# A change to a kernel

A Trainium2 kernel in raw Bass. Each change is traced through the code before it is run; then its result is given, and at the end why.

## The inputs

From the reference program:

~~~python
kernel_name = 'mk_vit_tower_d2_tok_img512_r4_e273f9'
~~~

The reference program's inputs, by name, type and shape:

~~~text
x: float32 [128, 2, 104, 104]
L0_tok_gamma: float32 [10, 104, 104]
L0_tok_beta: float32 [10, 104, 104]
L0_tok_W: float32 [128, 10, 8, 8]
L0_tok_b: float32 [128]
L0_attn_positions: float32 [256, 128]
L0_attn_scales: float32 [256]
L0_attn_values: float32 [256, 128]
L0_attn_W_out: float32 [128, 128]
L0_attn_b_out: float32 [128]
L0_ffn_weight: float32 [128, 128]
L1_ffn_router_w: float32 [64, 128]
L1_ffn_bias: float32 [64]
L1_ffn_shared_w_gate: float32 [2, 64, 128]
L1_ffn_shared_w_up: float32 [2, 64, 128]
L1_ffn_shared_w_down: float32 [2, 128, 64]
L1_ffn_w_gate: float32 [64, 64, 128]
L1_ffn_w_up: float32 [64, 64, 128]
L1_ffn_w_down: float32 [64, 128, 64]
~~~

## The kernel

This version passes the check below. Parts that the changes do not touch are left out, as marked.

~~~python
from contextlib import ExitStack
import concourse.bass as bass
from concourse import mybir
ALU = mybir.AluOpType
ACT = mybir.ActivationFunctionType
AX = mybir.AxisListType
F32 = mybir.dt.float32
BF16 = mybir.dt.bfloat16
I32 = mybir.dt.int32
RMAX = bass.bass_isa.ReduceOp.max
B, CH, S, PATCH, HP = 128, 2, 104, 8, 4
NI = S // PATCH
T = NI * NI
D = 128
NCTX = 5
K = CH * PATCH * PATCH
N = B * T
TG = 4
GA = -(-T // TG)
NN = 256
LN_EPS, TOK_EPS = 1e-5, 1e-7
FP8_MAX = 448.0
NPIX = float(2 * NCTX * S * S)
NPAD = NPIX - 2.0 * (S * S + 4 * (S - HP) ** 2)
# ... lines 25 to 30 left out
ZR = NE * CR
# ... lines 32 to 67 left out
def pipeline(eng, first, stop, parts, slots=2, begin=None, end=None):
    longest = max(lag for lag, _ in parts)
    begin = first if begin is None else begin
    end = stop + longest if end is None else end
    stretch(eng, begin, end, first + longest + slots, stop - 1, slots,
            lambda i, u: do_parts(parts, first, stop, slots, slots, i, u))
# ... lines 74 to 108 left out
def tiles_of(g, total=T):
    return min(TG, total - TG * g) if isinstance(g, int) else TG
def build(nc, io):
    def dram(name, shape):
        return nc.dram_tensor(name, shape, F32, kind="Internal").ap()
# ... lines 114 to 117 left out
    gbd = dram("gbd", (2, T * D))
    xed = dram("xed", (ZR + 128, XW))
    out = io["out"].rearrange("b t d -> (b t) d")
    with ExitStack() as ctx:
        def sb(name, shape, dt=F32, c=ctx):
            return c.enter_context(nc.sbuf_tensor(name, shape, dt))
        def sem(name):
            return ctx.enter_context(nc.semaphore(name))
        bank = [ctx.enter_context(nc.psum_tensor(f"bank{i}", [128, 512], F32)) for i in range(4)]
        wide = [ctx.enter_context(nc.psum_tensor(f"wide{i}", [128, 1024], F32)) for i in range(2)]
        ident = sb("ident", [128, 128])
        identb = sb("identb", [128, 128], BF16)
        ones = sb("ones", [128, 128])
        onesb = sb("onesb", [128, 128], BF16)
        before = sb("before", [128, 128])
        beforeb = sb("beforeb", [128, 128], BF16)
        eps_ln = sb("eps_ln", [128, 1])
        tenth = sb("tenth", [128, 1])
        wq = sb("wq", [128, 128], BF16)
        fscale = sb("fscale", [128, 4])
        front(nc, io, sb, bank, wide, dict(
            ident=ident, identb=identb, ones=ones, onesb=onesb, before=before, beforeb=beforeb,
            eps_ln=eps_ln, tenth=tenth, wq=wq, fscale=fscale), h1d, gbd, ytk)
        back(nc, io, sb, sem, bank, wide, dict(
            ident=ident, identb=identb, ones=ones, onesb=onesb, before=before, beforeb=beforeb,
            wq=wq, fscale=fscale, eps_ln=eps_ln), h1d, h3d, h4d, xed, ytk, out)
def front(nc, io, sb0, bank, wide, c, h1d, gbd, ytk):
    used = []
    def sem(name):
        used.append(nc.alloc_semaphore(name=name))
        return used[-1]
    with ExitStack() as ctx:
        def sb(name, shape, dt=F32):
            return sb0(name, shape, dt, ctx)
        ident, ones, onesb = c["ident"], c["ones"], c["onesb"]
        H = sb("H", [128, T * D])
        img = H[:, 0:CH * S * S].rearrange("p (c r w) -> p c r w", c=CH, r=S)
        tok = H[:, :].rearrange("p (t d) -> p t d", d=D)
        w5 = sb("w5", [128, NCTX, D])
        gam = sb("gam", [128, T, NCTX])
        bet = sb("bet", [128, T, NCTX])
        tokb = sb("tokb", [1, D])
        post = sb("post", [128, NN])
        possq = sb("possq", [128, NN])
        psqr = sb("psqr", [1, NN])
        psq_parts = sb("psq_parts", [1, 3, NN], BF16)
        psq3 = sb("psq3", [3, NN], BF16)
        valt = sb("valt", [128, NN])
        wot = sb("wot", [128, D])
        bout = sb("bout", [1, D])
        v2 = sb("v2", [128, 2, D])
        scb = sb("scb", [128, NN])
        wffn = sb("wffn", [128, D])
        part = sb("part", [128, 64])
        mstd = sb("mstd", [128, 2])
        rstd = sb("rstd", [128, 1])
        mstdT = sb("mstdT", [2, 128])
        eps_tok = sb("eps_tok", [128, 1])
        gbs = sb("gbs", [128, 4, D])
        xs = sb("xs", [128, 2, TG, NCTX, 128])
        weff = sb("weff", [128, 2, TG, NCTX, 128])
        gbx = sb("gbx", [2, 2, TG * D])
        bst = sb("bst", [128, TG, 6])
        mv = sb("mv", [128, 2, TG, 2])
        std = sb("std", [128, 2, TG])
        rs0 = sb("rs0", [128, 2, TG])
        vr = sb("vr", [128, TG])
# ... lines 185 to 198 stand in the diff
        hmax = sb("hmax", [128, T])
        hmin = sb("hmin", [128, T])
        hstd = sb("hstd", [128, T])
        am = sb("am", [128, 8])
        am2 = sb("am2", [128, 2])
        qtmp = sb("qtmp", [128, D])
        qm = sb("qm", [128, D])
        zeros = sb("zeros", [128, 768])
        ytz = ytk[:, :].rearrange("(p n) d -> p (n d)", p=128)
        s_img = [sem(f"s_img{i}") for i in range(4)]
        s_zero = sem("s_zero")
        yt_zero = sem("yt_zero")
        s_w = sem("s_w")
        s_const = sem("s_const")
# ... lines 213 to 218 stand in the diff
        s_gb = sem("s_gb")
        s_gbs = sem("s_gbs")
        s_gbo = sem("s_gbo")
        s_psq = sem("s_psq")
# ... lines 223 to 366 stand in the diff
        h0_ready = sem("h0_ready")
        bn0 = sem("bn0")
        mv0 = sem("mv0")
        std0 = sem("std0")
        rs0_ready = sem("rs0_ready")
# ... lines 372 to 397 left out
        s_am = sem("s_am")
        s_amall = sem("s_amall")
        psY = [bank[0], bank[1]]
        psT, psO = bank[2], bank[3]
        psD, psE = wide
# ... lines 403 to 415 stand in the diff
                                 zeros[:, :].unsqueeze(1).to_broadcast([128, nj, 768])).then_inc(yt_zero, 16)
                def store(g, slot, rnd):
                    nj = tiles_of(g)
# ... lines 419 to 431 stand in the diff
                    for j in range(nj):
                        ins = p.tensor_tensor(
                            weff[:, slot, j, :, :], w5[:, :, :],
                            gam[:, bass.ds(TG * g + j, 1), :].rearrange("p o c -> p (o c)").unsqueeze(2).to_broadcast([128, NCTX, 128]),
                            ALU.mult)
                    ins.then_inc(weff_ready, 1)
                def scale(g, slot, rnd):
                    nj = tiles_of(g)
                    p.wait_ge(r_ready, g + 1)
                    after(p, lg_ready, g)
                    p.tensor_tensor(lnr[:, 0:nj, :], rr[:, 0:nj, :],
                                    scb[:, :].unsqueeze(1).to_broadcast([128, nj, NN]), ALU.mult).then_inc(rs_ready, 1)
                pipeline(p, 0, GA, [(0, fold), (2, scale)])
                p.wait_ge(s_am, 1)
# ... lines 446 to 461 stand in the diff
                    for j in range(tiles_of(g)):
                        last = pe.transpose(psT[:, j * 128:(j + 1) * 128], xh[:, slot, j, :], ident[:, :])
                    last.then_inc(xt_done, 1)
# ... lines 465 to 474 stand in the diff
                    after(pe, eT_low, g)
                    after(pe, eT_high, g)
                    for j in range(tiles_of(g)):
                        for a in range(2):
                            last = pe.transpose(psE[:, (2 * j + a) * 128:(2 * j + a + 1) * 128],
                                                lg[:, slot, j, a * 128:(a + 1) * 128], ident[:, :])
                    last.then_inc(et_done, 1)
                def mix(g, slot, rnd):
                    pe.wait_ge(eT_low, g + 1)
                    pe.wait_ge(eT_high, g + 1)
                    after(pe, h1_ready, g)
                    for j in range(tiles_of(g)):
                        for a in range(2):
# ... lines 488 to 494 stand in the diff
                    a.wait_ge(conv_done, g + 1)
                    nj = tiles_of(g)
                    a.activation(tok[:, bass.ds(TG * g, nj), :], psY[slot][:, 0:nj * D].rearrange("p (j d) -> p j d", d=D),
                                 ACT.Copy, scale=rstd[:, 0:1]).then_inc(h0_ready, 1)
                def sqrt_var(g, slot, rnd):
                    a.wait_ge(mv0, g + 1)
                    after(a, rs0_ready, g - 1)
                    nj = tiles_of(g)
                    a.activation(std[:, slot, 0:nj], mv[:, slot, 0:nj, 1], ACT.Sqrt, bias=c["eps_ln"][:, :])\
                        .then_inc(std0, 1)
                def copy_xT(g, slot, rnd):
                    a.wait_ge(xt_done, g + 1)
                    after(a, cross_done, g)
                    nj = tiles_of(g)
                    a.activation(xT[:, 0:nj, :].rearrange("p j d -> p (j d)"), psT[:, 0:nj * D], ACT.Copy).then_inc(xT_ready, 1)
                def distance(g, slot, rnd):
                    nj = tiles_of(g)
                    a.wait_ge(d2_ready, g + 1)
                    a.activation(d2[:, 0:nj, :], d2[:, 0:nj, :], ACT.Sqrt).then_inc(dist_ready, 1)
                def inverse(g, slot, rnd):
                    nj = tiles_of(g)
                    a.wait_ge(dist_ready, g + 1)
                    after(a, lg_ready, g)
                    a.activation(lnr[:, 0:nj, :], d2[:, 0:nj, :], ACT.Ln, bias=c["tenth"][:, :]).then_inc(ln_ready, 1)
                    a.wait_ge(ln_ready, g + 1)
                    a.activation(rr[:, 0:nj, :], lnr[:, 0:nj, :], ACT.Exp, scale=-1.0).then_inc(r_ready, 1)
                def probs(g, slot, rnd):
                    a.wait_ge(mn_ready, g + 1)
                    after(a, rz_ready, g - 1)
                    for j in range(tiles_of(g)):
                        last = a.activation(lg[:, slot, j, :], lg[:, slot, j, :], ACT.Exp, scale=-1.0,
                                            bias=mn[:, slot, j:j + 1], accum_out=zz[:, slot, j:j + 1])
                    last.then_inc(ex_ready, 1)
                def copy_eT(g, slot, rnd):
                    nj = tiles_of(g)
                    a.wait_ge(et_done, g + 1)
                    after(a, out_done, g)
# ... lines 532 to 537 stand in the diff
                a.activation(hstd[:, :], mv1[:, :, 1], ACT.Sqrt, bias=c["eps_ln"][:, :]).then_inc(s_std1, 1)
            @block.vector
            def _(v):
                def stats(src, dst6, dst2, nj, done6, done2, g):
                    for j in range(nj):
                        last = v.bn_stats(dst6[:, j, :], src(j))
# ... lines 544 to 553 left out
                def normalise0(g, slot, rnd):
# ... lines 555 to 557 left out
                    v.reciprocal(rs0[:, slot, 0:nj], std[:, slot, 0:nj]).then_inc(rs0_ready, 1)
                    v.wait_ge(rs0_ready, g + 1)
                    for j in range(nj):
                        last = v.tensor_scalar(xh[:, slot, j, :], tok[:, bass.ds(TG * g + j, 1), :].rearrange("p o d -> p (o d)"),
                                               mv[:, slot, j, 0:1], rs0[:, slot, j:j + 1], ALU.subtract, ALU.mult)
# ... lines 563 to 575 left out
                def logits(g, slot, rnd):
# ... lines 577 to 583 left out
                    v.scalar_tensor_tensor(lg[:, slot, 0:nj, :], d2[:, 0:nj, :], 2.0, lnr[:, 0:nj, :],
                                           ALU.subtract, ALU.mult).then_inc(lg_ready, 1)
                    v.wait_ge(lg_ready, g + 1)
                    v.tensor_reduce(mn[:, slot, 0:nj], lg[:, slot, 0:nj, :], AX.X, ALU.min).then_inc(mn_ready, 1)
                def copy_eT(g, slot, rnd):
# ... lines 589 to 591 left out
                    if n:
                        v.tensor_copy(eT[:, 4:4 + 2 * n, :].rearrange("p j d -> p (j d)"),
# ... lines 594 to 596 left out
                def residual(g, slot, rnd):
                    nj = tiles_of(g)
                    v.wait_ge(ex_ready, g + 1)
                    v.reciprocal(rz[:, 0:nj], zz[:, slot, 0:nj]).then_inc(rz_ready, 1)
# ... lines 601 to 606 left out
                def stats1(g, slot, rnd):
                    nj = tiles_of(g)
                    v.wait_ge(h1_ready, g + 1)
                    here = tok[:, bass.ds(TG * g, nj), :]
                    v.tensor_reduce(hmax[:, bass.ds(TG * g, nj)], here, AX.X, ALU.max)
                    v.tensor_reduce(hmin[:, bass.ds(TG * g, nj)], here, AX.X, ALU.min)
                    stats(lambda j: tok[:, bass.ds(TG * g + j, 1), :].rearrange("p o d -> p (o d)"), bst1,
# ... lines 614 to 619 stand in the diff
                s_vf = s_end
                def link(ins):
                    count[0] += 1
                    ins.then_inc(s_vf, 1)
                    v.wait_ge(s_vf, count[0])
                v.wait_ge(mv1_ready, GA)
                link(v.tensor_tensor(hmax[:, :], hmax[:, :], mv1[:, :, 0], ALU.subtract))
                link(v.tensor_tensor(hmin[:, :], mv1[:, :, 0], hmin[:, :], ALU.subtract))
                link(v.tensor_tensor(hmax[:, :], hmax[:, :], hmin[:, :], ALU.max))
                v.wait_ge(s_std1, 1)
                link(v.reciprocal(hmin[:, :], hstd[:, :]))
                link(v.tensor_tensor(hmax[:, :], hmax[:, :], hmin[:, :], ALU.mult))
                link(v.tensor_reduce(am2[:, 0:1], hmax[:, :], AX.X, ALU.max))
                link(v.tensor_reduce(am[:, 2:3], wffn[:, :], AX.X, ALU.max))
                link(v.tensor_reduce(am[:, 3:4], wffn[:, :], AX.X, ALU.min))
# ... lines 635 to 638 left out
                link(v.reciprocal(am[:, 4:6], am[:, 0:2]))
# ... lines 640 to 652 left out
def rsqrt(v, var, eps, out, xe, half, done, base):
    v.tensor_scalar(xe, var, eps, None, ALU.add).then_inc(done, 1)
    v.wait_ge(done, base + 1)
    v.tensor_scalar(half.bitcast(I32), xe.bitcast(I32), 1, None, ALU.logical_shift_right).then_inc(done, 1)
    v.wait_ge(done, base + 2)
    v.tensor_scalar(out.bitcast(I32), half.bitcast(I32), -1.0, float(0x5F3759DF), ALU.mult, ALU.add).then_inc(done, 1)
    for k in range(3):
        v.wait_ge(done, base + 3 + 3 * k)
        v.tensor_tensor(half, out, out, ALU.mult).then_inc(done, 1)
        v.wait_ge(done, base + 4 + 3 * k)
        v.scalar_tensor_tensor(half, half, -0.5, xe, ALU.mult, ALU.mult).then_inc(done, 1)
        v.wait_ge(done, base + 5 + 3 * k)
        v.scalar_tensor_tensor(out, half, 1.5, out, ALU.add, ALU.mult).then_inc(done, 1)
    v.wait_ge(done, base + RSQRT_STEPS)
RSQRT_STEPS = 12
def back(nc, io, sb0, sem, bank, wide, c, h1d, h3d, h4d, xed, ytk, out):
    ident, identb, ones, onesb = c["ident"], c["identb"], c["ones"], c["onesb"]
    before, beforeb, wq, fscale = c["before"], c["beforeb"], c["wq"], c["fscale"]
    NB = B // 2
    GR = GA
# ... lines 673 to 675 left out
    def sb(name, shape, dt=F32):
        return sb0(name, shape, dt)
    def sb_early(name, shape, dt=F32):
        return sb0(name, shape, dt, early)
    def entries(engine, table, first, count, top):
        return nc.values_load_multi_w_load_instructions(
            table[0:1, bass.ds(first, count)], engines=[engine], min_val=0, max_val=top,
            skip_runtime_bounds_check_because="the chip computes the table and keeps it within the bounds")[1]
    wgu = sb("wgu", [128, NE, 2 * F])
    wdt = sb("wdt", [F, NE, D])
    rwt = sb("rwt", [128, NE])
    rbias = sb("rbias", [128, NE])
# ... lines 688 to 694 stand in the diff
    mask = sb("mask", [128, TG, NE], BF16)
    taken = sb("taken", [128, NE])
    first1 = sb("first1", [128, NE])
    h4 = sb("h4", [128, 2, TG, D])
    eiota = sb("eiota", [NE + 1, 2], I32)
    iiota = sb("iiota", [NE + 1, M0], I32)
    it = sb("it", [NE + 1, M0])
# ... lines 702 to 761 left out
    the = sb("the", [128, 2, TG, F])
# ... lines 763 to 804 left out
    SP, PE, DVE = mybir.EngineType.SP, mybir.EngineType.PE, mybir.EngineType.DVE
    with nc.Block() as block:
        @block.gpsimd
        def _(p):
            p.memset(h1s[:, :, :, :], 0.0).then_inc(n["s_h1"], 1)
            p.memset(xe[:, :], 1.0).then_inc(n["s_xe"], 1)
            p.memset(zrow[:, 0:XB], 0.0)
            p.memset(zrow[:, XB:XW], OUTSIDE).then_inc(n["s_c"], 1)
            p.memset(lo[:, :, :], BIG)
            p.memset(taken[:, :], 0.0)
            p.memset(col[:, :], 0.0)
            p.iota(eiota[:, :], [[0, 2]], base=0, channel_multiplier=1)
            p.iota(tokeni[:, :], [[0, 1]], base=0, channel_multiplier=NY)
            p.iota(iiota[:, :], [[128, M0]], base=0, channel_multiplier=0).then_inc(n["s_c"], 1)
            def scatter(g, slot, rnd):
                nj = tiles_of(g)
                p.wait_ge(n["row_r"], g + 1)
                p.wait_ge(n["rank_r"], g + 1)
                p.wait_ge(n["base_r"], g + 1)
                p.wait_ge(n["idx_r"], g + 1)
                p.nop(nofuse=True)
                for j in range(nj):
                    for k in range(TOPK):
                        p.indirect_dma_start(
                            xed[:, :], bass.IndirectOffsetOnAxis(ap=idxs[:, slot, j, k:k + 1], axis=0),
                            xr[:, slot, j, :], None, bounds_check=ZR - 1, oob_is_err=False).then_inc(scat[slot], 16)
                        after(p, n["paced"], TOPK * TG * g + TOPK * j + k)
                        p.nop(nofuse=True)
                        p.memset(pace[:, :], 0.0).then_inc(n["paced"], 1)
            def spread(q, slot, rnd):
                p.wait_ge(n["idxy_r"], q + 1)
                p.wait_ge(n["yo_r"], q + 1)
                p.nop(nofuse=True)
                for j in range(TG):
                    p.indirect_dma_start(
                        ytk[:, :], bass.IndirectOffsetOnAxis(ap=idxy[:, slot, j:j + 1], axis=0),
                        yo[:, slot, j, :], None, bounds_check=128 * NY - 1, oob_is_err=False).then_inc(yo_out[slot], 16)
                    after(p, n["paced"], TOPK * T + TG * q + j)
                    p.nop(nofuse=True)
                    p.memset(pace[:, :], 0.0).then_inc(n["paced"], 1)
            pipeline(p, 0, GR, [(0, scatter)], 4)
            pipeline(p, 0, NQ, [(0, spread)], ES)
        @block.sync
        def _(sp):
            def load_h1(g, slot, rnd):
                after(sp, n["h2_r"], g - 1)
                src = h1d[bass.ds(2 * g, 2), :, :].rearrange("b t d -> t b d")
                sp.dma_start(h1s[:, slot, 0:4:2, :], src[0:HALF[0]]).then_inc(h1_in[slot], 16)
                sp.dma_start(h1s[0:HALF[1], slot, 1:4:2, :], src[HALF[0]:T]).then_inc(h1_in[slot], 16)
            def store_h3(g, slot, rnd):
                sp.wait_ge(n["h3_r"], g + 1)
                dst = h3d[bass.ds(2 * T * g, 2 * T), :].rearrange("(b t) d -> t b d", t=T)
                sp.dma_start(dst[0:HALF[0]], h3[:, slot, 0:4:2, :]).then_inc(h3_out[slot], 16)
                sp.dma_start(dst[HALF[0]:T], h3[0:HALF[1], slot, 1:4:2, :]).then_inc(h3_out[slot], 16)
# ... lines 859 to 876 left out
            def load_rows(q, slot, rnd):
                rows = entries(SP, tin, TG * q, TG, ZR)
# ... lines 879 to 905 left out
            rows = [(0, load_rows)]
# ... lines 907 to 924 left out
        def _(pe):
# ... lines 926 to 945 left out
            def scores(g, slot, rnd):
                pe.wait_ge(n["xnT_r"], g + 1)
                after(pe, n["e_r"], 2 * g)
                for i in range(2):
                    for h, m in enumerate(HALF):
                        dst = (pS0, pS1)[h][0:m, 256 * i:256 * i + T]
                        last = pe.matmul(dst, xnT[:, i, 128 * h:128 * h + m], xnT[:, i, 0:T], start=True, stop=True)
                last.then_inc(n["s_done"], 1)
            def mix(g, slot, rnd):
# ... lines 955 to 969 left out
            def route(g, slot, rnd):
# ... lines 971 to 975 left out
                for j in range(nj):
                    dst = rB[:, j * NE:(j + 1) * NE]
# ... lines 978 to 989 left out
            def count(g, slot, rnd):
# ... lines 991 to 993 left out
                for j in range(nj):
                    dst = rB[:, 256 + j * NE:256 + (j + 1) * NE]
# ... lines 996 to 1042 left out
            def first_rows():
                pe.wait_ge(n["first_v"], 1)
                pe.matmul(rB[:, 0:NE], ones[0:NE, :], diag[:, :], start=True, stop=True).then_inc(n["first_p"], 1)
            def lists_early():
                pe.wait_ge(n["early_v"], 1)
                pe.transpose(rB[0:NE, 0:128], taken[:, :], ident[:, :]).then_inc(n["early_p"], 1)
# ... lines 1049 to 1058 left out
            def lists_late():
                pe.wait_ge(n["late_v"], 1)
                pe.transpose(rB[0:NE, 0:128], taken[:, :], ident[:, :]).then_inc(n["late_p"], 1)
# ... lines 1062 to 1086 left out
        def _(a):
# ... lines 1088 to 1097 left out
            def expo(g, slot, rnd):
# ... lines 1099 to 1101 left out
                for h, (e, ps, m) in enumerate(((e0, pS0, HALF[0]), (e1, pS1, HALF[1]))):
                    for i in range(2):
                        last = a.activation(e[0:m, i, 0:T], ps[0:m, 256 * i:256 * i + T], ACT.Exp, scale=SCALE,
                                            accum_out=zsum[0:m, slot, 2 * i + h:2 * i + h + 1])
# ... lines 1106 to 1344 left out
                def link(ins):
                    count[0] += 1
                    ins.then_inc(n[name], 1)
                    v.wait_ge(n[name], count[0])
# ... lines 1349 to 1528 left out
    arrays, io = {}, {}
    for name, a in lay_out(inputs).items():
        arrays[f"in_{name}"] = _np.ascontiguousarray(a)
        io[name] = nc.dram_tensor(f"in_{name}", arrays[f"in_{name}"].shape, F32, kind="ExternalInput").ap()
# ... lines 1533 to 1536 left out
~~~

## The check

Each version is built for the chip and then run in the instruction-level simulator with its race detector on. The run must end, and the outputs must be finite and agree with the reference within bounds. A version can fail by a data race, a semaphore race, a deadlock, NaN or inf, wrong values, a read of memory that it has not written, or a refusal by the build. The simulator fills memory that was never written with NaN and refuses most reads of bytes that still belong to an earlier tile.

## Change 1, to the kernel above

~~~diff
--- before.py
+++ after.py
@@ -185,14 +185,13 @@
         xsq = sb("xsq", [128, 2, TG])
         xh = sb("xh", [128, 2, TG, D])
         xT = sb("xT", [128, TG, D])
-        d2 = sb("d2", [128, TG, NN])
-        lnr = sb("lnr", [128, TG, NN])
-        rr = sb("rr", [128, TG, NN])
-        lg = sb("lg", [128, 2, TG, NN])
+        big = sb("big", [128, 6 * TG * NN])
+        d2, lnr, rr = (big[:, i * TG * NN:(i + 1) * TG * NN].rearrange("p (j n) -> p j n", j=TG) for i in range(3))
+        lg = big[:, 3 * TG * NN:5 * TG * NN].rearrange("p (s j n) -> p s j n", s=2, j=TG)
         mn = sb("mn", [128, 2, TG])
         zz = sb("zz", [128, 2, TG])
         rz = sb("rz", [128, TG])
-        eT = sb("eT", [128, TG * 2, 128])
+        eT = big[:, 5 * TG * NN:6 * TG * NN].rearrange("p (j d) -> p j d", d=128)
         bst1 = sb("bst1", [128, TG, 6])
         mvs = sb("mvs", [128, TG, 2])
         mv1 = sb("mv1", [128, T, 2])
@@ -213,6 +212,7 @@
         s_fix = sem("s_fix")
         s_vc = sem("s_vc")
         s_sq = sem("s_sq")
+        s_sh = sem("s_sh")
         s_var = sem("s_var")
         s_mstd = sem("s_mstd")
         s_mT = sem("s_mT")
@@ -223,144 +223,144 @@
         s_psp = sem("s_psp")
         s_ps3 = sem("s_ps3")
         s_v2 = sem("s_v2")
-        with nc.Block() as block:
-            @block.sync
-            def _(sp):
-                for i in range(4):
-                    w = CH * S * S // 4
-                    sp.dma_start(H[:, i * w:(i + 1) * w], io["ximg"][:, i * w:(i + 1) * w]).then_inc(s_img[i], 16)
-                for dst, src in ((w5, "w5"), (gam, "gam"), (bet, "bet")):
-                    sp.dma_start(dst[:, :, :], io[src]).then_inc(s_w, 16)
-                for dst, src in ((tokb, "tokb"), (post, "post"), (valt, "valt"), (wot, "wot"),
-                                 (bout, "bout"), (wffn, "wffn")):
-                    sp.dma_start(dst[:, :], io[src]).then_inc(s_w, 16)
-                sp.dma_start(scb[:, :], io["scales"].partition_broadcast(128)).then_inc(s_w, 16)
-                sp.wait_ge(s_gbs, 1)
-                for q in range(2):
-                    sp.dma_start(gbd[q, 0:128 * D].rearrange("(p d) -> p d", d=D), gbs[:, q, :]).then_inc(s_gbo, 16)
-                    sp.dma_start(gbd[q, 128 * D:T * D].rearrange("(p d) -> p d", d=D),
-                                 gbs[0:T - 128, 2 + q, :]).then_inc(s_gbo, 16)
-                sp.wait_ge(s_psp, 3)
-                for k in range(3):
-                    sp.dma_start(psq3[k:k + 1, :], psq_parts[:, k, :]).then_inc(s_ps3, 16)
-                sp.wait_ge(s_gbo, 64)
-                sp.wait_ge(s_ps3, 48)
-            @block.gpsimd
-            def _(g):
-                g.memset(c["ident"][:, :], 0.0).then_inc(s_const, 1)
-                g.memset(c["before"][:, :], 0.0).then_inc(s_const, 1)
-                g.memset(c["ones"][:, :], 1.0).then_inc(s_const, 1)
-                g.memset(c["onesb"][:, :], 1.0).then_inc(s_const, 1)
-                g.memset(c["eps_ln"][:, :], LN_EPS).then_inc(s_const, 1)
-                g.memset(c["tenth"][:, :], 0.1).then_inc(s_const, 1)
-                g.memset(eps_tok[:, :], TOK_EPS).then_inc(s_const, 1)
-                g.memset(zeros[:, :], 0.0).then_inc(s_zero, 1)
-                g.wait_ge(s_const, 7)
-                g.affine_select(out=ident[:, :], in_=ident[:, :], compare_op=ALU.not_equal, fill=1.0, base=0,
-                                pattern=[[-1, 128]], channel_multiplier=1).then_inc(s_fix, 1)
-                g.affine_select(out=c["before"][:, :], in_=c["before"][:, :], compare_op=ALU.is_ge, fill=1.0,
-                                base=0, pattern=[[-1, 128]], channel_multiplier=1).then_inc(s_fix, 1)
-                g.wait_ge(s_fix, 2)
-                g.tensor_copy(c["identb"][:, :], ident[:, :]).then_inc(s_fix, 1)
-                g.tensor_copy(c["beforeb"][:, :], c["before"][:, :]).then_inc(s_fix, 1)
-                g.wait_ge(s_fix, 4)
-            def edges(v, sign, dst, link):
-                at = dst
-                for w0 in (0, S - HP):
-                    link(v.tensor_reduce(part[:, at:at + 1], img[:, :, :, w0:w0 + HP], AX.XYZ, ALU.add))
-                    at += 1
-                for r0 in (0, S - HP):
-                    link(v.tensor_reduce(part[:, at:at + 1], img[:, :, r0:r0 + HP, :], AX.XYZ, ALU.add))
-                    at += 1
-                for w0 in (0, S - HP):
-                    for r0 in (0, S - HP):
-                        link(v.tensor_reduce(part[:, at:at + 1], img[:, :, r0:r0 + HP, w0:w0 + HP], AX.XYZ, ALU.add))
-                        at += 1
-            def weigh(v, link, base, dst):
-                link(v.tensor_reduce(part[:, 30:31], part[:, base:base + 4], AX.X, ALU.add))
-                link(v.tensor_reduce(part[:, 31:32], part[:, base + 4:base + 8], AX.X, ALU.add))
-                link(v.tensor_reduce(part[:, 32:33], part[:, base + 8:base + 12], AX.X, ALU.add))
-                link(v.scalar_tensor_tensor(part[:, 33:34], part[:, 30:31], 5.0, part[:, 32:33], ALU.mult, ALU.add))
-                link(v.scalar_tensor_tensor(dst, part[:, 31:32], -2.0, part[:, 33:34], ALU.mult, ALU.add))
-            @block.vector
-            def _(v):
-                count = [0]
-                def link(ins):
-                    count[0] += 1
-                    ins.then_inc(s_vc, 1)
-                    v.wait_ge(s_vc, count[0])
-                w = CH * S * S // 4
-                for i in range(4):
-                    v.wait_ge(s_img[i], 16)
-                    link(v.tensor_reduce(part[:, i:i + 1], H[:, i * w:(i + 1) * w], AX.X, ALU.add))
-                edges(v, 1, 4, link)
-                weigh(v, link, 0, part[:, 40:41])
-                v.tensor_scalar(mstd[:, 0:1], part[:, 40:41], -1.0 / NPIX, None, ALU.mult).then_inc(s_mstd, 1)
-                v.wait_ge(s_sq, 4)
-                edges(v, 1, 20, link)
-                for i in range(4):
-                    link(v.tensor_copy(part[:, 16 + i:17 + i], part[:, 50 + i:51 + i]))
-                weigh(v, link, 16, part[:, 41:42])
-                v.wait_ge(s_mstd, 1)
-                link(v.tensor_tensor(part[:, 42:43], mstd[:, 0:1], mstd[:, 0:1], ALU.mult))
-                link(v.scalar_tensor_tensor(part[:, 43:44], part[:, 42:43], NPAD, part[:, 41:42], ALU.mult, ALU.add))
-                v.tensor_scalar(part[:, 44:45], part[:, 43:44], 1.0 / NPIX, None, ALU.mult).then_inc(s_var, 1)
-                v.wait_ge(s_mstd, 2)
-                v.reciprocal(rstd[:, :], mstd[:, 1:2]).then_inc(s_mstd, 1)
-                v.wait_ge(s_mT, 1)
-                v.tensor_copy(mstdT[:, :], bank[2][0:2, 0:128]).then_inc(s_mT, 1)
-                v.wait_ge(s_w, 160)
-                v.tensor_tensor(possq[:, :], post[:, :], post[:, :], ALU.mult).then_inc(s_psq, 1)
-                v.wait_ge(s_psq, 1)
-                v.tensor_scalar(post[:, :], post[:, :], -2.0, None, ALU.mult).then_inc(s_psq, 1)
-                v.wait_ge(s_psq, 3)
-                for k in range(3):
-                    src = bank[3][0:1, 0:NN] if k == 0 else psqr[:, :]
-                    v.tensor_copy(psq_parts[:, k, :], src).then_inc(s_psp, 1)
-                    v.wait_ge(s_psp, k + 1)
-                    if k < 2:
-                        link(v.tensor_tensor(psqr[:, :], src, psq_parts[:, k, :], ALU.subtract))
-                v.wait_ge(s_v2, 1)
-                v.tensor_copy(v2[:, :, :].rearrange("p a d -> p (a d)"), bank[1][:, 0:2 * D]).then_inc(s_v2, 1)
-                v.wait_ge(s_gb, 1)
-                v.tensor_copy(gbs[:, 0:2, :].rearrange("p a d -> p (a d)"), bank[0][:, 0:2 * D]).then_inc(s_gb, 1)
-                v.tensor_copy(gbs[0:T - 128, 2:4, :].rearrange("p a d -> p (a d)"),
-                              bank[0][0:T - 128, 2 * D:4 * D]).then_inc(s_gbs, 1)
-                v.wait_ge(s_gb, 2)
-            @block.scalar
-            def _(a):
-                w = CH * S * S // 4
-                a.wait_ge(s_mstd, 1)
-                for i in range(4):
-                    a.activation(H[:, i * w:(i + 1) * w], H[:, i * w:(i + 1) * w], ACT.Square, bias=mstd[:, 0:1],
-                                 accum_out=part[:, 50 + i:51 + i]).then_inc(s_sq, 1)
-                a.wait_ge(s_const, 7)
-                a.wait_ge(s_var, 1)
-                a.activation(mstd[:, 1:2], part[:, 44:45], ACT.Sqrt, bias=eps_tok[:, :]).then_inc(s_mstd, 1)
-            @block.tensor
-            def _(pe):
-                pe.wait_ge(s_w, 160)
-                pe.wait_ge(s_const, 7)
-                pe.wait_ge(s_fix, 4)
-                for half, (p0, n) in enumerate(((0, 128), (128, T - 128))):
-                    for q, src in enumerate((gam, bet)):
-                        dst = bank[0][0:n, (2 * half + q) * D:(2 * half + q + 1) * D]
-                        for k in range(NCTX):
-                            last = pe.matmul(dst, src[:, p0:p0 + n, k], w5[:, k, :], start=(k == 0),
-                                             stop=(k == NCTX - 1 and q == 0))
-                        if q == 1:
-                            last = pe.matmul(dst, ones[0:1, 0:n], tokb[:, :], start=False, stop=True)
-                last.then_inc(s_gb, 1)
-                for a in range(2):
-                    dst = bank[1][:, a * D:(a + 1) * D]
-                    pe.matmul(dst, valt[:, a * 128:(a + 1) * 128], wot[:, :], start=True, stop=False)
-                    last = pe.matmul(dst, ones[0:1, :], bout[:, :], start=False, stop=True)
-                last.then_inc(s_v2, 1)
-                pe.wait_ge(s_mstd, 2)
-                pe.transpose(bank[2][0:2, 0:128], mstd[:, :], ident[:, :]).then_inc(s_mT, 1)
-                pe.wait_ge(s_psq, 2)
-                pe.matmul(bank[3][0:1, 0:NN], ones[:, 0:1], possq[:, :], start=True, stop=True).then_inc(s_psq, 1)
+        def begin_sp(sp):
+            w = CH * S * S // 4
+            for i in range(4):
+                sp.dma_start(H[:, i * w:(i + 1) * w], io["ximg"][:, i * w:(i + 1) * w]).then_inc(s_img[i], 16)
+            for dst, src in ((w5, "w5"), (gam, "gam"), (bet, "bet")):
+                sp.dma_start(dst[:, :, :], io[src]).then_inc(s_w, 16)
+            for dst, src in ((tokb, "tokb"), (post, "post"), (valt, "valt"), (wot, "wot"),
+                             (bout, "bout"), (wffn, "wffn")):
+                sp.dma_start(dst[:, :], io[src]).then_inc(s_w, 16)
+            sp.dma_start(scb[:, :], io["scales"].partition_broadcast(128)).then_inc(s_w, 16)
+        def store_rows(sp):
+            sp.wait_ge(s_gbs, 1)
+            for q in range(2):
+                sp.dma_start(gbd[q, 0:128 * D].rearrange("(p d) -> p d", d=D), gbs[:, q, :]).then_inc(s_gbo, 16)
+                sp.dma_start(gbd[q, 128 * D:T * D].rearrange("(p d) -> p d", d=D),
+                             gbs[0:T - 128, 2 + q, :]).then_inc(s_gbo, 16)
+            sp.wait_ge(s_gbo, 64)
+        def store_squares(sp):
+            sp.wait_ge(s_psp, 3)
+            for k in range(3):
+                sp.dma_start(psq3[k:k + 1, :], psq_parts[:, k, :]).then_inc(s_ps3, 16)
+        def constants(g):
+            g.memset(c["ident"][:, :], 0.0).then_inc(s_const, 1)
+            g.memset(c["before"][:, :], 0.0).then_inc(s_const, 1)
+            g.memset(c["ones"][:, :], 1.0).then_inc(s_const, 1)
+            g.memset(c["onesb"][:, :], 1.0).then_inc(s_const, 1)
+            g.memset(c["eps_ln"][:, :], LN_EPS).then_inc(s_const, 1)
+            g.memset(c["tenth"][:, :], 0.1).then_inc(s_const, 1)
+            g.memset(eps_tok[:, :], TOK_EPS).then_inc(s_const, 1)
+            g.memset(zeros[:, :], 0.0).then_inc(s_zero, 1)
+            g.wait_ge(s_const, 7)
+            g.affine_select(out=ident[:, :], in_=ident[:, :], compare_op=ALU.not_equal, fill=1.0, base=0,
+                            pattern=[[-1, 128]], channel_multiplier=1).then_inc(s_fix, 1)
+            g.affine_select(out=c["before"][:, :], in_=c["before"][:, :], compare_op=ALU.is_ge, fill=1.0,
+                            base=0, pattern=[[-1, 128]], channel_multiplier=1).then_inc(s_fix, 1)
+            g.wait_ge(s_fix, 2)
+            g.tensor_copy(c["identb"][:, :], ident[:, :]).then_inc(s_fix, 1)
+            g.tensor_copy(c["beforeb"][:, :], c["before"][:, :]).then_inc(s_fix, 1)
+            g.wait_ge(s_fix, 4)
+        EDGES = [img[:, :, :, w0:w0 + HP] for w0 in (0, S - HP)] + [img[:, :, r0:r0 + HP, :] for r0 in (0, S - HP)]
+        CORNERS = [img[:, :, r0:r0 + HP, w0:w0 + HP] for w0 in (0, S - HP) for r0 in (0, S - HP)]
+        def weigh(v, link, base, dst):
+            link(v.tensor_reduce(part[:, 30:31], part[:, base:base + 4], AX.X, ALU.add))
+            link(v.tensor_reduce(part[:, 31:32], part[:, base + 4:base + 8], AX.X, ALU.add))
+            link(v.tensor_reduce(part[:, 32:33], part[:, base + 8:base + 12], AX.X, ALU.add))
+            link(v.scalar_tensor_tensor(part[:, 33:34], part[:, 30:31], 5.0, part[:, 32:33], ALU.mult, ALU.add))
+            link(v.scalar_tensor_tensor(dst, part[:, 31:32], -2.0, part[:, 33:34], ALU.mult, ALU.add))
+        def statistics(v):
+            count = [0]
+            def link(ins):
+                count[0] += 1
+                ins.then_inc(s_vc, 1)
+                v.wait_ge(s_vc, count[0])
+            w = CH * S * S // 4
+            for i in range(4):
+                v.wait_ge(s_img[i], 16)
+                link(v.tensor_reduce(part[:, i:i + 1], H[:, i * w:(i + 1) * w], AX.X, ALU.add))
+                if i == 0:
+                    v.tensor_scalar(part[:, 60:61], part[:, 0:1], -1.0 / w, None, ALU.mult).then_inc(s_sh, 1)
+                    v.wait_ge(s_sh, 1)
+            for i, view in enumerate(EDGES + CORNERS):
+                link(v.tensor_reduce(part[:, 4 + i:5 + i], view, AX.XYZ, ALU.add))
+            weigh(v, link, 0, part[:, 40:41])
+            v.tensor_scalar(mstd[:, 0:1], part[:, 40:41], -1.0 / NPIX, None, ALU.mult).then_inc(s_mstd, 1)
+            v.wait_ge(s_mstd, 1)
+            link(v.tensor_tensor(part[:, 42:43], part[:, 60:61], part[:, 60:61], ALU.mult))
+            link(v.tensor_tensor(part[:, 45:46], part[:, 60:61], mstd[:, 0:1], ALU.subtract))
+            link(v.tensor_tensor(part[:, 46:47], part[:, 45:46], part[:, 45:46], ALU.mult))
+            v.wait_ge(s_sq, 12)
+            weigh(v, link, 16, part[:, 41:42])
+            link(v.scalar_tensor_tensor(part[:, 43:44], part[:, 42:43], NPAD, part[:, 41:42], ALU.mult, ALU.add))
+            v.scalar_tensor_tensor(part[:, 44:45], part[:, 43:44], 1.0 / NPIX, part[:, 46:47], ALU.mult, ALU.subtract)\
+                .then_inc(s_var, 1)
+            v.wait_ge(s_gb, 1)
+            v.tensor_copy(gbs[:, 0:2, :].rearrange("p a d -> p (a d)"), wide[0][:, 0:2 * D]).then_inc(s_gb, 1)
+            v.tensor_copy(gbs[0:T - 128, 2:4, :].rearrange("p a d -> p (a d)"),
+                          wide[0][0:T - 128, 2 * D:4 * D]).then_inc(s_gbs, 1)
+            v.wait_ge(s_mstd, 2)
+            v.reciprocal(rstd[:, :], mstd[:, 1:2]).then_inc(s_mstd, 1)
+            v.wait_ge(s_mT, 1)
+            v.tensor_copy(mstdT[:, :], bank[2][0:2, 0:128]).then_inc(s_mT, 1)
+            v.wait_ge(s_w, 160)
+            v.tensor_tensor(possq[:, :], post[:, :], post[:, :], ALU.mult).then_inc(s_psq, 1)
+            v.wait_ge(s_psq, 1)
+            v.tensor_scalar(post[:, :], post[:, :], -2.0, None, ALU.mult).then_inc(s_psq, 1)
+            v.wait_ge(s_v2, 1)
+            v.tensor_copy(v2[:, :, :].rearrange("p a d -> p (a d)"), wide[0][:, 512:512 + 2 * D]).then_inc(s_v2, 1)
+            v.wait_ge(s_psq, 3)
+            for k in range(3):
+                src = wide[1][0:1, 0:NN] if k == 0 else psqr[:, :]
+                v.tensor_copy(psq_parts[:, k, :], src).then_inc(s_psp, 1)
+                v.wait_ge(s_psp, k + 1)
+                if k < 2:
+                    link(v.tensor_tensor(psqr[:, :], src, psq_parts[:, k, :], ALU.subtract))
+            v.wait_ge(s_gb, 2)
+        def squares(a):
+            w = CH * S * S // 4
+            a.wait_ge(s_const, 7)
+            a.activation(part[:, 62:63], eps_tok[:, :], ACT.Sqrt).then_inc(s_sh, 1)
+            a.wait_ge(s_sh, 2)
+            for i in range(4):
+                a.wait_ge(s_img[i], 16)
+                a.activation(big[:, 0:w], H[:, i * w:(i + 1) * w], ACT.Square, bias=part[:, 60:61],
+                             accum_out=part[:, 16 + i:17 + i]).then_inc(s_sq, 1)
+                a.wait_ge(s_sq, i + 1)
+            for i, view in enumerate(EDGES + CORNERS):
+                _, rows, cols = view.shape[1:]
+                a.activation(big[:, 0:CH * rows * cols].rearrange("p (c r w) -> p c r w", c=CH, r=rows), view, ACT.Square,
+                             bias=part[:, 60:61], accum_out=part[:, 20 + i:21 + i]).then_inc(s_sq, 1)
+                a.wait_ge(s_sq, 5 + i)
+            a.wait_ge(s_var, 1)
+            a.activation(mstd[:, 1:2], part[:, 44:45], ACT.Sqrt, bias=eps_tok[:, :]).then_inc(s_mstd, 1)
+        def small_products(pe):
+            pe.wait_ge(s_w, 160)
+            pe.wait_ge(s_const, 7)
+            pe.wait_ge(s_fix, 4)
+            for half, (p0, n) in enumerate(((0, 128), (128, T - 128))):
+                for q, src in enumerate((gam, bet)):
+                    dst = wide[0][0:n, (2 * half + q) * D:(2 * half + q + 1) * D]
+                    for k in range(NCTX):
+                        last = pe.matmul(dst, src[:, p0:p0 + n, k], w5[:, k, :], start=(k == 0),
+                                         stop=(k == NCTX - 1 and q == 0))
+                    if q == 1:
+                        last = pe.matmul(dst, ones[0:1, 0:n], tokb[:, :], start=False, stop=True)
+            last.then_inc(s_gb, 1)
+            for a in range(2):
+                dst = wide[0][:, 512 + a * D:512 + (a + 1) * D]
+                pe.matmul(dst, valt[:, a * 128:(a + 1) * 128], wot[:, :], start=True, stop=False)
+                last = pe.matmul(dst, ones[0:1, :], bout[:, :], start=False, stop=True)
+            last.then_inc(s_v2, 1)
+        def turn_moments(pe):
+            pe.wait_ge(s_mstd, 2)
+            pe.transpose(bank[2][0:2, 0:128], mstd[:, :], ident[:, :]).then_inc(s_mT, 1)
+        def position_squares(pe):
+            pe.wait_ge(s_psq, 2)
+            pe.matmul(wide[1][0:1, 0:NN], ones[:, 0:1], possq[:, :], start=True, stop=True).then_inc(s_psq, 1)
         xs_in = [sem(f"xs_in{i}") for i in range(2)]
+        gb_in = [sem(f"gb_in{i}") for i in range(2)]
         h1_out = [sem(f"h1_out{i}") for i in range(2)]
         weff_ready = sem("weff_ready")
         conv_done = sem("conv_done")
@@ -403,13 +403,16 @@
         with nc.Block() as block:
             @block.sync
             def _(sp):
-                def load(g, slot, rnd):
+                begin_sp(sp)
+                def load_x(g, slot, rnd):
                     nj = tiles_of(g)
                     after(sp, conv_done, g - 1)
                     sp.dma_start(xs[:, slot, 0:nj, :, :], io["xcol"][:, bass.ds(TG * g, nj), :, :])\
                         .then_inc(xs_in[slot], 16)
+                def load_gb(g, slot, rnd):
+                    nj = tiles_of(g)
                     sp.dma_start(gbx[:, slot, 0:nj * D], gbd[:, bass.ds(TG * D * g, nj * D)])\
-                        .then_inc(xs_in[slot], 16)
+                        .then_inc(gb_in[slot], 16)
                 def clear(g, slot, rnd):
                     nj = tiles_of(g)
                     sp.dma_start(ytz[:, bass.ds(TG * TOPK * D * g, nj * TOPK * D)].rearrange("p (j n) -> p j n", n=768),
@@ -419,13 +422,21 @@
                     sp.wait_ge(h1_ready, g + 1)
                     sp.dma_start(h1d[:, bass.ds(TG * g, nj), :], tok[:, bass.ds(TG * g, nj), :])\
                         .then_inc(h1_out[slot], 16)
+                for g in range(2):
+                    load_x(g, g, 0)
+                store_rows(sp)
+                for g in range(2):
+                    load_gb(g, g, 0)
+                store_squares(sp)
                 sp.wait_ge(s_zero, 1)
-                pipeline(sp, 0, GA, [(0, load), (2, clear), (5, store)])
+                pipeline(sp, 0, GA, [(0, load_x), (0, load_gb), (2, clear), (5, store)], begin=2)
                 sp.wait_ge(yt_zero, 16 * GA)
                 sp.wait_ge(h1_out[0], 16 * (-(-GA // 2)))
                 sp.wait_ge(h1_out[1], 16 * (GA // 2))
             @block.gpsimd
             def _(p):
+                constants(p)
+                p.wait_ge(s_w, 160)
                 def fold(g, slot, rnd):
                     nj = tiles_of(g)
                     after(p, conv_done, g - 1)
@@ -446,16 +457,19 @@
                 p.partition_all_reduce(am[:, 0:2], am2[:, :], 128, RMAX).then_inc(s_amall, 1)
             @block.tensor
             def _(pe):
-                def conv(g, slot, rnd):
-                    pe.wait_ge(xs_in[slot], 32 * (rnd + 1))
+                def conv_x(g, slot, rnd):
+                    pe.wait_ge(xs_in[slot], 16 * (rnd + 1))
                     pe.wait_ge(weff_ready, g + 1)
                     after(pe, h0_ready, g - 1)
                     for j in range(tiles_of(g)):
-                        dst = psY[slot][:, j * D:(j + 1) * D]
                         for k in range(NCTX):
-                            pe.matmul(dst, xs[:, slot, j, k, :], weff[:, slot, j, k, :], start=(k == 0), stop=False)
-                        last = pe.matmul(dst, mstdT[:, :], gbx[:, slot, j * D:(j + 1) * D], start=False, stop=True)
-                    last.then_inc(conv_done, 1)
+                            pe.matmul(psY[slot][:, j * D:(j + 1) * D], xs[:, slot, j, k, :], weff[:, slot, j, k, :],
+                                      start=(j == 0 and k == 0), stop=False)
+                def conv_gb(g, slot, rnd):
+                    nj = tiles_of(g)
+                    pe.wait_ge(gb_in[slot], 16 * (rnd + 1))
+                    pe.matmul(psY[slot][:, 0:nj * D], mstdT[:, :], gbx[:, slot, 0:nj * D], start=False, stop=True)\
+                        .then_inc(conv_done, 1)
                 def turn(g, slot, rnd):
                     pe.wait_ge(xh_ready, g + 1)
                     after(pe, xT_ready, g)
@@ -465,10 +479,14 @@
                 def cross(g, slot, rnd):
                     pe.wait_ge(xT_ready, g + 1)
                     after(pe, d2_ready, g)
-                    for j in range(tiles_of(g)):
-                        dst = psD[:, j * NN:(j + 1) * NN]
-                        pe.matmul(dst, xT[:, j, :], post[:, :], start=True, stop=False)
-                        last = pe.matmul(dst, onesb[0:3, :], psq3[:, :], start=False, stop=True)
+                    pe.wait_ge(s_ps3, 48)
+                    nj = tiles_of(g)
+                    for j in range(0, nj, 2):
+                        m = min(2, nj - j)
+                        for i in range(j, j + m):
+                            pe.matmul(psD[:, i * NN:(i + 1) * NN], xT[:, i, :], post[:, :], start=(i == j), stop=False)
+                        last = pe.matmul(psD[:, j * NN:(j + m) * NN], onesb[0:3, :],
+                                         psq3[:, :].unsqueeze(1).to_broadcast([3, m, NN]), start=False, stop=True)
                     last.then_inc(cross_done, 1)
                 def turn_probs(g, slot, rnd):
                     pe.wait_ge(ex_ready, g + 1)
@@ -488,7 +506,15 @@
                             last = pe.matmul(psO[:, j * D:(j + 1) * D], eT[:, 2 * j + a, :], v2[:, a, :],
                                              start=(a == 0), stop=(a == 1))
                     last.then_inc(out_done, 1)
-                pipeline(pe, 0, GA, [(2, turn), (4, turn_probs), (2, cross), (4, mix), (0, conv)])
+                small_products(pe)
+                conv_x(0, 0, 0)
+                turn_moments(pe)
+                position_squares(pe)
+                pe.wait_ge(s_mT, 2)
+                conv_gb(0, 0, 0)
+                conv_x(1, 1, 0)
+                conv_gb(1, 1, 0)
+                pipeline(pe, 0, GA, [(2, turn), (4, turn_probs), (2, cross), (4, mix), (0, conv_x), (0, conv_gb)], begin=2)
             @block.scalar
             def _(a):
                 def copy_h0(g, slot, rnd):
@@ -532,6 +558,8 @@
                     n = min(nj, 2)
                     a.activation(eT[:, 0:2 * n, :].rearrange("p j d -> p (j d)"), psE[:, 0:n * 256], ACT.Copy)\
                         .then_inc(eT_low, 1)
+                squares(a)
+                a.wait_ge(s_mstd, 3)
                 pipeline(a, 0, GA, [(2, copy_xT), (4, copy_eT), (3, probs), (1, sqrt_var), (2, distance), (2, inverse),
                                     (0, copy_h0)])
                 a.wait_ge(mv1_ready, GA)
@@ -614,6 +642,7 @@
                           lambda j: mvs[:, j, :], nj, bn1, mvs_ready, g)
                     v.wait_ge(mvs_ready, g + 1)
                     v.tensor_copy(mv1[:, bass.ds(TG * g, nj), :], mvs[:, 0:nj, :]).then_inc(mv1_ready, 1)
+                statistics(v)
                 pipeline(v, 0, GA, [(3, logits), (4, copy_eT), (2, dist2), (1, stats0), (1, normalise0), (4, residual),
                                     (5, stats1)])
                 count = [0]
@@ -688,7 +717,7 @@
     sgu = sb("sgu", [128, 4 * F])
     sdt = sb("sdt", [128, D])
     zrow = sb("zrow", [128, XW])
-    pace = sb("pace", [128, 256])
+    pace = sb("pace", [128, 1])
     h3s = sb("h3s", [128, 4, TG, D])
     xr = sb("xr", [128, 4, TG, XW])
     xrk = xr[:, :, :, :].bitcast(BF16)
~~~

### Trace

1. The diff, in order.
   - Hunk 1: `d2`, `lnr`, `rr`, `lg` and `eT` become views of `big`, [128, 6144] F32.
   - Hunk 2: new semaphore `s_sh`.
   - Hunk 3: the separate first block becomes helper functions. Shifted squares go to scratch `big`. Small products move to `wide[0]` and `wide[1]`. New `gb_in[2]`.
   - Sync: `load` splits into `load_x` and `load_gb`; groups 0 and 1 are peeled; `begin=2`.
   - GpSimd: `constants(p)`, then a wait on `s_w`.
   - Tensor: `conv_x` and `conv_gb`, a wider `cross`, a peeled start.
   - Scalar: `squares(a)`, then `s_mstd` 3.
   - Vector: `statistics(v)`.
   - Back: `pace` shrinks to [128, 1].

2. `big` sizes. TG*NN = 1024, so d2, lnr and rr fill 0:3072, lg fills 3072:5120 and eT fills 5120:6144. The old tensors held 1024*3 + 2048 + 1024 = 6144 elements, so space does not grow. The scratch is w = 2*104*104/4 = 5408 wide, reaching into eT. Can a scratch write hit live data? All twelve scratch writes come from ScalarE, each followed by its own wait (`s_sq` i+1, then 5+i up to 12). VectorE passes `v.wait_ge(s_sq, 12)` before its pipeline. GpSimd's `scale` waits for `r_ready`, which comes after `squares`. The scratch is finished before any real use.

3. H holds the image and then `tok` (21632 elements each). Does `copy_h0` overwrite image pixels still being read? ScalarE reads end at `s_sq` 12. VectorE image reductions are all linked before its `s_mstd` increment. ScalarE passes `a.wait_ge(s_mstd, 3)` before the pipeline. Closed by that line.

4. Variance. part[60] = c = minus the mean of the first quarter. part[45] = c - mstd0, where mstd0 = -mean, hence mean + c. Then part[44] = (weighted sum + NPAD*c²)/NPIX - (mean + c)², a correct shifted variance. Quarter sums sit at 16:20 and the eight edge and corner sums at 20:28, the range `weigh(v, link, 16, ...)` reads.

5. `s_mstd`: VectorE raises it to 1. ScalarE raises it to 2 only after `s_var`, which follows VectorE's wait for 1. VectorE raises it to 3 after waiting for 2. One order only. `s_mT` goes PE then VectorE; `s_psq` goes VectorE, VectorE, PE, each behind a wait. `s_gb` goes PE then VectorE.

6. `s_sh` has two writers. VectorE, at i == 0: `v.tensor_scalar(part[:, 60:61], ...).then_inc(s_sh, 1)` and then `v.wait_ge(s_sh, 1)`. ScalarE: `a.wait_ge(s_const, 7)`, `a.activation(part[:, 62:63], eps_tok[:, :], ACT.Sqrt).then_inc(s_sh, 1)`, `a.wait_ge(s_sh, 2)`. Does anything order the two increments? ScalarE's depends only on the seven GpSimd memsets; VectorE's depends on the first image DMA and a 5408-element reduction. Neither engine waits for the other between them.
   ScalarE first: `s_sh` = 1 from the Sqrt, and VectorE's wait for 1 passes while its tensor_scalar may still run. VectorE first: the wait passes on its own increment. So value 1 can be reached by different increments, and the wait does not establish the write it follows. ScalarE's wait for 2 needs both and is sound for its `bias=part[:, 60:61]`.

7. Does that loose wait also give a data race on part[60]? VectorE's next reader of it is the square into part[42], after many linked instructions with completion waits and `s_mstd` 1. The Trainium skill says the DVE queue is strict FIFO, that a back-to-back read after write there is unsafe without a semaphore, and that one intervening operation removed the stale read in its measurement. Many operations intervene, so the value is likely right; the semaphore ambiguity stands by itself.

8. PSUM of the small products. gb uses wide[0] columns 0:512 (one bank), v2 uses 512:768 (the next bank). VectorE copies gb after `s_gb`, while of `wide[0]` PE may write only the other bank. `cross` reaches wide[0] after xh and xT, later than VectorE's v2 copy. `position_squares` uses wide[1], read before `psq_parts`; `turn_probs` comes far later.

9. `conv_x` has start only at j = 0, k = 0. The Trainium skill says that flag clears written bits for the whole 2 KiB bank on the touched quadrants. psY is 512 F32, one bank; j = 1..3 then overwrite on their first matmul and accumulate after, and `conv_gb` adds over nj*128 columns. Last group: 169 - 168 = 1 token, 128 columns. `cross` starts each pair's 512-column bank once and adds [3, 2, 256] over 512 columns; the last group has m = 1.

10. Ring counts. For g = 2, `load_x` waits `conv_done` 1, and `load_gb` follows it on the same issuing queue, so gbx slot 0 is free. `xs_in` and `gb_in` each rise 16 per round; g = 20 gives rnd 10 and a wait for 176, and group 22's load waits for `conv_done` 21. g = 42 uses slot 0, rnd 21, wait 352. `begin=2` starts lag-0 parts at group 2 and lag-2 parts at group 0. The body of `stretch` is left out.

11. Can the peeled start block? PE small_products → VectorE gbs → SP store_rows → load_gb 0. PE conv_x(0) needs only load_x and fold. turn_moments needs ScalarE's sqrt, which needs VectorE's variance. VectorE's mstdT needs turn_moments, then position_squares needs `s_psq` 2, then psq_parts reaches SP's store_squares. SP issues load_gb before that wait, and ScalarE needs only `s_mstd` 3. No cycle appears.

12. `pace` with one element per partition still gets a legal memset with the same `paced` increment; other uses are not printed.

13. Weighing: buffers, accumulation, round counts and the wait graph close. The fault left is step 6: VectorE's wait for `s_sh` 1 can be met by ScalarE's unordered increment. It sits early in the kernel and depends on no data. The forecast is a semaphore race; a pass would require the detector to tolerate the shared count.

Verdict before the run: it fails with a semaphore race (chance of passing: 14 in 100).

### Result

The version failed with a semaphore race.

~~~text
SemaphoreRace: DVE (I-1228) waits for semaphore $111 s_sh >= 1, which can be met by Activation (I-943) (incremented it to 1) and also by DVE (I-1226) (incremented it to 2): on hardware the wait may pass after either.
~~~

## Trying a fix

Step 6 found this fault. DVE I-1226 is the `tensor_scalar` into `part[:, 60:61]`, I-1228 the wait for `s_sh` 1, and Activation I-943 the early `Sqrt`. The repair must keep that `Sqrt` off `s_sh`; its own semaphore preserves its early place.

~~~diff
--- before.py
+++ after.py
@@ -214,4 +214,5 @@
         s_sq = sem("s_sq")
         s_sh = sem("s_sh")
+        s_warm = sem("s_warm")
         s_var = sem("s_var")
         s_mstd = sem("s_mstd")
@@ -322,6 +323,7 @@
             w = CH * S * S // 4
             a.wait_ge(s_const, 7)
-            a.activation(part[:, 62:63], eps_tok[:, :], ACT.Sqrt).then_inc(s_sh, 1)
-            a.wait_ge(s_sh, 2)
+            a.activation(part[:, 62:63], eps_tok[:, :], ACT.Sqrt).then_inc(s_warm, 1)
+            a.wait_ge(s_warm, 1)
+            a.wait_ge(s_sh, 1)
             for i in range(4):
                 a.wait_ge(s_img[i], 16)
~~~

With the patch `s_sh` has one increment, from VectorE, so both waits for 1 establish the write of `part[:, 60:61]`. `s_warm` has one increment and one wait, both on ScalarE. One more semaphore is allocated, likely within the 256 on the core, of which some are reserved. The other shared counts printed, `s_mstd`, `s_mT`, `s_psq`, `s_gb` and `s_v2`, are ordered by waits. The main risk is a second fault hidden in the merged start or in left-out lines, so a pass is likely but not certain. Chance of passing: 82 in 100.

The patched version passed the check.

The run confirms that the split counts clear the reported race; no second fault showed. It was not run on a chip. The patch cures the fault and keeps the early `Sqrt`, at the price of one semaphore and one more wait instruction; the old wait for `s_sh` 2 already covered the completion of the `Sqrt`. "The repair must keep that `Sqrt` off `s_sh`" is too strong: a wait of ScalarE for `s_sh` 1 before the `Sqrt` would also order the increments, but would give up its early place.

## Why change 1 failed

For a wait for at least a count, an increment it did not count, but that could meet it in place of a counted one, is safe only when ordered after the wait or after the increments it counted; the message applies this rule. Before the change `s_sh` did not exist: ScalarE's squares waited for `s_mstd` 1, and its own increment followed `s_var`. Harm on a chip is unlikely, because many linked instructions precede VectorE's next read of `part[:, 60:61]`, but no run there shows it.

The trace in hindsight. Step 6 decided it: it named both increments, the missing order and the wait for 1 that either meets. Step 7 correctly separated the ambiguity from a stale value; the first printed VectorE reader of `part[:, 60:61]` is the square into `part[:, 42:43]`, after three more quarter sums, eight edge and corner sums and five `weigh` instructions, all linked. Recounted: scratch width 5408, twelve `s_sq` increments, waits of 176 at group 20 and 352 at group 42, one token in the last group; all hold. Step 10 left `stretch` open, and step 12 left other uses of `pace` open. The patched version changes only the semaphores around the early `Sqrt`, so it keeps the `begin=2` calls, the one-column `pace`, the `big` views, the split loads and the merged matmuls, and under this check those doubts close.

To carry over. When a semaphore has more than one source of increments, check every wait below the total: each increment that the wait does not count, but that could meet it in place of a counted one, must be ordered after the wait or after the increments that it counts. Otherwise the wait does not say which of them has happened.
